# A change to a kernel

A Trainium2 kernel in raw Bass. Each change is traced through the code before it is run; then its result is given, and at the end why.

## The kernel

This version passes the check below. Parts that the changes do not touch are left out, as marked.

~~~python
from contextlib import ExitStack
import concourse.bass as bass
from concourse import mybir
F32 = mybir.dt.float32
BF16 = mybir.dt.bfloat16
U32 = mybir.dt.uint32
I32 = mybir.dt.int32
ALU = mybir.AluOpType
ACT = mybir.ActivationFunctionType
AX = mybir.AxisListType.X
P = 128
B, SEQ, D = 8, 256, 256
TILES = B * SEQ // P
SPARE = 4
KC = D // P
CTX = 77
H, HD, PAD = 16, 16, 32
HC = H // 4
VW = HD + 1
MEM, SH, SD_ = 64, 4, 64
SVW = SD_ + 1
# ... lines 22 to 29 left out
PACKS = {
# ... lines 31 to 35 left out
                ("ff2", FF // P * D)],
    "L1_xattn": [(w + n, c) for n in "12" for w, c in (("wq", KC * H * PAD), ("wk", KC * H * PAD),
# ... lines 38 to 44 stand in the diff
    "L3_ffn": [("cn1", KC * D), ("cn2", KC * 128), ("cn3", 64), ("cn4", 1), ("gc1", KC * 128), ("gc2", 64),
               ("gc3", 1)],
}
ROWS = {
    "L0_attn": [("v1", SH * SVW), ("b1", HID), ("b2", D)],
    "L0_xattn": [("bv", H * VW), ("bo", D)],
    "L0_ffn": [("rb", E_ROUTED)],
# ... lines 52 to 70 stand in the diff
def Bag(**things):
    return type("Bag", (), things)
def places(fields):
    at, out = 0, {}
# ... lines 75 to 80 left out
class SignalPool:
# ... lines 82 to 88 left out
    def lanes(self, name, n):
        sems = self.sems.setdefault(name, [])
        while len(sems) < n:
            sems.append(self.ctx.enter_context(self.nc.semaphore(f"{name}_{len(sems)}")))
        self.raised.setdefault(name, [0, 0])
        return sems
class Signals:
    def __init__(self, pool, stage, trips, lanes, ahead=(), **per):
        self.stage, self.trips, self.lanes, self.per = stage, trips, lanes, per
        at = {n: pool.called(stage, n) for n in per}
        self.sems = {n: pool.lanes(at[n], lanes) for n in per}
        self.before = [(sem, value) for n in ("done", "zT") if n in pool.sems
                       for sem, value in zip(pool.sems[n], pool.raised[n]) if value]
        self.base = {n: list(pool.raised[at[n]]) for n in per}
        for n, k in per.items():
            for lane in range(lanes):
                pool.raised[at[n]][lane] += trips * k + (n in ahead)
        self.ends = [pool.raised["done"][lane] for lane in (0, 1)]
    def up(self, name, lane=0):
        return self.sems[name][lane], 1
    def at(self, name, lane, trip, n):
        k = self.per[name]
        assert n <= k, (self.stage, name, n, k)
        return self.sems[name][lane], trip * k + (self.base[name][lane] + n)
class Chain:
    def __init__(self, eng, sig, lane, trip):
        self.eng, self.sig, self.lane, self.trip, self.n = eng, sig, lane, trip, 0
    def link(self, ins):
        self.n += 1
        ins.then_inc(*self.sig.up("dve_step", self.lane))
        self.eng.wait_ge(*self.sig.at("dve_step", self.lane, self.trip, self.n))
# ... lines 120 to 124 left out
class Carve:
    def __init__(self, tensor, size):
        self.tensor, self.size, self.at = tensor, size, 0
    def take(self, *shape, dt=None):
        n = 1
        for s in shape:
            n *= s
        words = n if dt is None else (n + 1) // 2
        ap = self.tensor[:, self.at:self.at + words]
        self.at += words
        assert self.at <= self.size, (self.at, self.size)
        if dt is not None:
            ap = ap.bitcast(dt)
        if len(shape) == 2:
            ap = ap.rearrange("p (a b) -> p a b", a=shape[0])
        if len(shape) == 3:
            ap = ap.rearrange("p (a b c) -> p a b c", a=shape[0], b=shape[1])
        return ap
def enter(k, eng, sig):
    for sem, value in sig.before:
        eng.wait_ge(sem, value)
    sem, value = k.loaded[sig.stage]
    if value:
        eng.wait_ge(sem, value)
def hold(k, eng, name):
    eng.sem_inc(k.held[name], 1)
# ... lines 151 to 156 left out
def w_of(k, stage, name, rows=None):
    at, n = k.pack[stage][name]
    ap = k.slot[stage][:, at:at + n]
    return ap if rows is None else ap.rearrange("p (r n) -> p r n", r=rows)
def row_of(k, stage, name):
    at, n = k.rows[stage][name]
    return k.rowslot[stage][0:1, at:at + n]
def spread_of(k, stage, name):
    at, n = k.spread[stage][name]
    return k.slot[stage][:, at:at + n]
def col_of(k, name, c=0, parts=P):
    at, _ = k.colpos[name]
    return k.cols[0:parts, at + c:at + c + 1]
def scalar_of(k, name, parts=P):
# ... lines 171 to 173 left out
    at, n = k.maskpos[name]
    return k.masks[:, at:at + n]
RSQRT_STEPS = 10
# ... lines 177 to 180 left out
    for _ in range(3):
# ... lines 182 to 184 left out
def layernorm(k, ch, src, dst, st):
    v = k.nc.vector
    for t in (0, 1):
        ins = v.bn_stats(st[:, 6 * t:6 * t + 6], src[:, t, :])
# ... lines 189 to 191 left out
        ins = v.bn_aggr(st[:, 12 + 2 * t:14 + 2 * t], st[:, 6 * t:6 * t + 6])
# ... lines 193 to 195 left out
    for t in (0, 1):
        ins = v.tensor_scalar(dst[:, t, :], src[:, t, :], st[:, 12 + 2 * t:13 + 2 * t], st[:, 18 + t:19 + t],
                              ALU.subtract, ALU.mult)
# ... lines 199 to 207 stand in the diff
    hold(k, dve, "vector")
    for t in (0, 1):
        k.nc.vector.bn_stats(k.stats[:, bass.ds((tile + t) * 6, 6)], k.xs[:, bass.ds(tile + t, 1), :].squeeze(1))
def norms_vector(k, dve, s):
    v = k.nc.vector
    ch = Chain(dve, s.sig, 0, 0)
    hold(k, dve, "vector")
# ... lines 215 to 221 stand in the diff
    ch.link(ins)
    ch.link(v.tensor_scalar(k.var, k.norm[:, 0:TILES, 1:2].rearrange("p t o -> p (t o)"), LN_EPS, None, ALU.add))
    rsqrt(k, ch.link, k.rstd[:, 0:TILES], k.var, k.newton)
    ch.close()
def ln_apply(k, trip, lane, lanes, dst):
    x, tiles = x_of(k, trip, lane, lanes), bass.ts(trip * lanes + lane, 2)
    norm, rstd = k.norm[:, tiles, :], k.rstd[:, tiles]
    for t in (0, 1):
        ins = k.nc.vector.tensor_scalar(dst[:, t, :], x[:, t, :], norm[:, t, 0:1], rstd[:, t:t + 1], ALU.subtract,
                                        ALU.mult)
# ... lines 232 to 241 left out
def later_z_vector(k, dve, sig, bufs, trip):
    for lane, buf in enumerate(bufs):
        dve.wait_ge(*sig.at("zT_ps", lane, trip, 1))
# ... lines 245 to 252 left out
def products(k, out, pairs, row=None, start=True):
    n = len(pairs) + (row is not None)
    for i, (lhsT, rhs) in enumerate(pairs):
        ins = k.nc.tensor.matmul(out, lhsT, rhs, start=start and i == 0, stop=i == n - 1)
    if row is not None:
        ins = k.nc.tensor.matmul(out, k.ones[0:1, 0:out.shape[0]], row, start=False, stop=True)
    return ins
def proj_feature(k, out, w, src, cols, n):
    return products(k, out, [(w[:, c, cols:cols + n], src[:, c, :]) for c in range(KC)])
def proj_token(k, out, src, t, w, row=None, kc=KC):
    return products(k, out, [(src[:, c, t:t + P], w[:, c, :]) for c in range(kc)], row)
# ... lines 264 to 266 left out
    return Bag(p=p, rounds=SELF if kind == "self" else CROSS, causal=kind == "self", width=width,
               ones=width < PAD, vw=width + (width < PAD), nk=P if kind == "self" else CTX, scale=scale, topk=topk)
# ... lines 269 to 277 left out
    buf.qT = c.take(HC, SEQ)
    buf.kT = c.take(HC, 4 * (SEQ if a.causal else CTX))
# ... lines 280 to 282 left out
    buf.raw = c.take(HC, P)
    buf.o = c.take(2, H * a.width)
    if a.width == HD:
        buf.oT = buf.raw.rearrange("p c q -> p (c q)").rearrange("p (c q) -> p c q", c=H * HD // P)
    else:
        buf.oT = c.take(H * a.width // P, SEQ)
    buf.m, buf.rec, buf.sums = c.take(H), c.take(H), c.take(H)
    if a.topk:
        buf.left = c.take(4, 512)
        buf.top = c.take(H, 4 * 8)
def place(a, r, c, i):
    chunks, nkb = a.rounds[r][1:]
    return (c, i) if nkb == 1 else (2 * (c - chunks[0]) + i // 2, i % 2 * nkb)
def scores_tensor(k, pe, sig, lane, trip, a, buf, r, banks_):
    t, chunks, nkb = a.rounds[r]
# ... lines 298 to 303 left out
    for b in banks_:
# ... lines 305 to 309 left out
        keys = cut(buf.kT[:, c, :], head=4)[:, h0:h0 + n, 0:nkb * a.nk]
# ... lines 311 to 314 left out
        ins = k.nc.tensor.matmul(out, buf.qT[:, c, t * P:(t + 1) * P], keys, start=not a.causal, stop=True,
                                 skip_group_check=a.causal)
    return ins
def half_views(k, lane, a, buf, r, lo):
    t, chunks, nkb = a.rounds[r]
# ... lines 320 to 324 left out
    s_ps, s_sb, at = half_views(k, lane, a, buf, r, lo)
# ... lines 326 to 329 left out
    left, top = half_views(k, lane, a, Bag(s=buf.left), r, lo)[1], buf.top[:, at, :]
# ... lines 331 to 345 left out
    s_ps, s_sb, at = half_views(k, lane, a, buf, r, lo)
# ... lines 347 to 353 left out
    s_ps, left, _ = half_views(k, lane, a, Bag(s=buf.left), r, lo)
# ... lines 355 to 359 left out
    s_ps, s_sb, at = half_views(k, lane, a, buf, r, lo)
# ... lines 361 to 365 left out
        ins = k.nc.scalar.activation(s_sb[:, h, :], s_ps[:, h, :], ACT.Exp, scale=a.scale, bias=m)
    ins.then_inc(*sig.up("prob", lane))
def probs_scalar(k, act, sig, lane, trip, a, buf, r, half, lo):
    _, s_sb, _ = half_views(k, lane, a, buf, r, lo)
    act.wait_ge(*sig.at(a.p + "s_sb", lane, trip, 2 * r + half + 1))
    k.nc.scalar.activation(s_sb, s_sb, ACT.Exp, scale=a.scale).then_inc(*sig.up(a.p + "prob", lane))
# ... lines 372 to 377 left out
    t, chunks, nkb = a.rounds[r]
# ... lines 379 to 394 left out
    t, chunks, nkb = a.rounds[r]
# ... lines 396 to 405 left out
    t, chunks, nkb = a.rounds[r]
# ... lines 407 to 420 left out
    t, chunks, nkb = a.rounds[r]
    at, n = chunks[0], len(chunks)
# ... lines 423 to 428 left out
        ins = k.nc.tensor.transpose(bank(k, lane, 1)[:, c * P:(c + 1) * P], buf.raw[:, c, :], k.ident[:, :])
# ... lines 430 to 432 left out
    t, chunks, nkb = a.rounds[r]
    at, n = 4 * chunks[0], 4 * len(chunks)
    e = a.width
    rec = buf.rec[:, 0:n]
# ... lines 437 to 447 left out
def attention_tensor(k, pe, sig, trip, a, bufs, after_first=None):
    for lane, r, before, other, turned in attention_units(a):
# ... lines 450 to 455 left out
            scores_tensor(k, pe, sig, lane, trip, a, buf, r, (2, 3)).then_inc(*sig.up(a.p + "s_ps", lane))
# ... lines 457 to 463 left out
            scores_tensor(k, pe, sig, lane, trip, a, buf, r, (1,)).then_inc(*sig.up(a.p + "s_ps", lane))
def attention_scalar(k, act, sig, trip, a, bufs, after_first=None):
    for lane, r, before, other, turned in attention_units(a):
# ... lines 467 to 482 left out
def attention_vector(k, dve, sig, trip, chains, a, bufs, after_first=None, lane_done=None):
    for lane, r, before, other, turned in attention_units(a):
        ch, buf = chains[lane], bufs[lane]
# ... lines 486 to 516 left out
def out_tensor(k, pe, sig, lane, trip, a, buf, w, row, kc=KC):
    pe.wait_ge(*sig.at(a.p + "oT", lane, trip, 1))
    for t in (0, 1):
        ins = proj_token(k, bank(k, lane, 0)[:, t * D:(t + 1) * D], buf.oT, t * P, w, row, kc)
    ins.then_inc(*sig.up("out_ps", lane))
def residual_vector(k, dve, sig, lane, trip, i=0):
# ... lines 523 to 527 left out
def zT_tensor(k, pe, sig, trip, bufs, at=1):
    for lane, buf in enumerate(bufs):
        pe.wait_ge(*sig.at("z", lane, trip, 1))
        transpose_z_tensor(k, pe, sig, lane, trip, buf.z, bank(k, lane, at)).then_inc(*sig.up("zT_ps", lane))
def zT_scalar(k, act, sig, trip, bufs, at=1):
# ... lines 533 to 539 left out
    for _ in range(lanes):
        bufs.append(Bag(z=c.take(2, D), zT=c.take(KC, SEQ), st=c.take(22)))
    return c, bufs
def cross_qkv_tensor(k, pe, sig, lane, trip, a, buf, stage, n=""):
# ... lines 544 to 547 left out
    wq, wk, wv = (w_of(k, stage, w + n, KC) for w in ("wq", "wk", "wv"))
# ... lines 549 to 557 left out
        ins = k.nc.scalar.activation(buf.qT[:, c, :], bank(k, lane, c // 2)[:, c % 2 * SEQ:(c % 2 + 1) * SEQ],
                                     ACT.Identity, bias=col_of(k, bq, c))
# ... lines 560 to 563 left out
    at, _ = k.colpos[bk]
# ... lines 565 to 568 left out
    v.tensor_copy(buf.v[0:CTX, 0, :], bank(k, lane, 3)[0:CTX, 0:H * VW]).then_inc(*sig.up(a.p + "kv", lane))
def keys_vector(k, dve, sig, bufs):
    for buf in bufs:
        ins = k.nc.vector.memset(buf.kT, 0.0)
# ... lines 573 to 578 left out
def xattn_plan(k, stage, topk):
    a = attention("cross", topk=topk)
    c, bufs = lane_buffers(k)
    for buf in bufs:
        buf.ctxT = c.take(KC, CTX)
        attention_buffers(c, a, buf)
    more = {"kept": 2} if topk else {}
    norms = norms_plan(k, stage)
    sig = Signals(k.signals, stage, B // 2, 2, AHEAD, z=1, zT_ps=1, zT=1, ctx=1, qkv_ps=1, q=1, kv=1, oT_ps=1, oT=1,
                  out_ps=1, done=1, dve_step=k.steps[stage], **attention_signals(a), **more)
    return Bag(norms=norms, a=a, bufs=bufs, sig=sig, stage=stage)
def xattn_tensor(k, pe, s):
    enter(k, pe, s.sig)
    zT_tensor(k, pe, s.sig, 0, s.bufs)
    with pe.Fori(0, s.sig.trips) as trip:
        cross_qkv_tensor(k, pe, s.sig, 0, trip, s.a, s.bufs[0], s.stage)
        second = lambda: cross_qkv_tensor(k, pe, s.sig, 1, trip, s.a, s.bufs[1], s.stage)
        if not s.a.topk:
            second()
        attention_tensor(k, pe, s.sig, trip, s.a, s.bufs, second if s.a.topk else None)
        for lane, buf in enumerate(s.bufs):
            oT_tensor(k, pe, s.sig, lane, trip, s.a, buf)
        zT_tensor(k, pe, s.sig, trip + 1, s.bufs)
        for lane, buf in enumerate(s.bufs):
            out_tensor(k, pe, s.sig, lane, trip, s.a, buf, w_of(k, s.stage, "wo", KC), row_of(k, s.stage, "bo"))
def xattn_scalar(k, act, s):
    enter(k, act, s.sig)
    zT_scalar(k, act, s.sig, 0, s.bufs)
    with act.Fori(0, s.sig.trips) as trip:
        q_scalar(k, act, s.sig, 0, trip, s.a, s.bufs[0], s.stage + "_bq")
        second = lambda: q_scalar(k, act, s.sig, 1, trip, s.a, s.bufs[1], s.stage + "_bq")
        if not s.a.topk:
            second()
        attention_scalar(k, act, s.sig, trip, s.a, s.bufs, second if s.a.topk else None)
        for lane, buf in enumerate(s.bufs):
            oT_scalar(k, act, s.sig, lane, trip, s.a, buf)
        zT_scalar(k, act, s.sig, trip + 1, s.bufs)
def xattn_vector(k, dve, s):
    enter(k, dve, s.sig)
    norms_vector(k, dve, s.norms)
    first_z_vector(k, s.sig, s.bufs)
    keys_vector(k, dve, s.norms.keys, s.bufs)
    with dve.Fori(0, s.sig.trips) as trip:
        chains = [Chain(dve, s.sig, lane, trip) for lane in (0, 1)]
        for lane in (0, 1):
            stats_vector(k, dve, s.sig, lane, trip)
        cross_kv_vector(k, dve, s.sig, 0, trip, s.a, s.bufs[0], s.stage + "_bk")
        second = lambda: cross_kv_vector(k, dve, s.sig, 1, trip, s.a, s.bufs[1], s.stage + "_bk")
        if not s.a.topk:
            second()
        attention_vector(k, dve, s.sig, trip, chains, s.a, s.bufs, second if s.a.topk else None)
        later_z_vector(k, dve, s.sig, s.bufs, trip)
        for lane, buf in enumerate(s.bufs):
            residual_vector(k, dve, s.sig, lane, trip)
        for ch in chains:
            ch.close()
def xattn_gpsimd(k, pool, s):
    enter(k, pool, s.sig)
    with pool.Fori(0, s.sig.trips) as trip:
        for lane, buf in enumerate(s.bufs):
            context_gpsimd(k, pool, s.sig, lane, trip, buf)
# ... lines 640 to 1613 left out
GROUPS = NH1 // 4
# ... lines 1615 to 1719 left out
def L2_attn_scalar(k, act, s):
    sig, a = s.sig, k.nc.scalar.activation
    enter(k, act, sig)
    with act.Fori(0, sig.trips) as trip:
        for lane, buf in enumerate(s.bufs):
            act.wait_ge(*sig.at("zT_ps", lane, trip, 1))
            a(buf.zT.rearrange("p c t -> p (c t)"), k.ps[:, 3 * lane, :], ACT.Copy).then_inc(*sig.up("zT", lane))
        for lane, buf in enumerate(s.bufs):
            for g in range(GROUPS):
                act.wait_ge(*sig.at("s_ps", lane, trip, g + 1))
# ... lines 1730 to 1733 left out
                a(s.prob[:, g % 2], k.ps[:, 3 * (g % 2):3 * (g % 2) + 3, :], ACT.Exp, scale=NH1 ** -0.5)\
                    .then_inc(*sig.up("prob", lane))
# ... lines 1736 to 1742 left out
def L2_attn_vector(k, dve, s):
# ... lines 1744 to 1750 left out
    with dve.Fori(0, sig.trips) as trip:
# ... lines 1752 to 1756 left out
        for lane, buf in enumerate(s.bufs):
# ... lines 1758 to 1761 left out
            v.tensor_copy(buf.v1[:, :, :, 0:1],
                          k.ps[:, 3 * lane + 1, 0:2 * NH1].rearrange("p (t h o) -> p t h o", t=2, o=1))\
                .then_inc(*sig.up("kv", lane))
# ... lines 1765 to 1769 left out
            split_vector(k, ch.link, qkm, buf.rest[0:NH1], buf.parts[0:NH1]).then_inc(*sig.up("parts", lane))
        for lane, buf in enumerate(s.bufs):
            for pair in range(GROUPS // 2):
# ... lines 1773 to 1775 left out
                v.tensor_copy(buf.raw[:, 2 * pair:2 * pair + 2, :].rearrange("p g t -> p (g t)"),
                              k.ps[:, 6 + pair % 2, :]).then_inc(*sig.up("raw", lane))
        for lane, buf in enumerate(s.bufs):
            ch = chains[lane]
            out, sums, rec = (buf.oT[0:NH1, i, :] for i in range(3))
            dve.wait_ge(*s.moved.at("heads", lane, trip, 2 * 4 * 16))
            ch.link(v.reciprocal(rec, sums))
            v.tensor_tensor(out, out, rec, ALU.mult).then_inc(*sig.up("oT", lane))
        for lane, buf in enumerate(s.bufs):
            ch = chains[lane]
            x = x_of(k, trip, lane)
            dve.wait_ge(*sig.at("out_ps", lane, trip, 1))
            v.tensor_tensor(x, x, k.ps[:, lane, :].rearrange("p (t d) -> p t d", t=2), ALU.add)\
                .then_inc(*sig.up("done", lane))
# ... lines 1790 to 1795 stand in the diff
    buf.seT, buf.norm, buf.slots = c.take(KC, SLOTS), c.take(3 * SC), w_of(k, "L2_ffn", "slots", SC)
    buf.ex = c.take(SC, SEQ)
# ... lines 1798 to 1803 left out
    norms = norms_plan(k, "L2_ffn")
# ... lines 1805 to 1841 left out
def combined_tensor(k, pe, s, e):
# ... lines 1843 to 1847 left out
    ins.then_inc(*s.sig.up("out_ps"))
def slot_zT_tensor(k, pe, s, f, first):
# ... lines 1850 to 1853 left out
    transpose_z_tensor(k, pe, s.sig, 0, f, s.buf.zn, k.ps[:, 0, :]).then_inc(*s.sig.up("zT_ps"))
# ... lines 1855 to 2289 left out
def L3_ffn_scalar(k, act, s):
    sig, a = s.sig, k.nc.scalar.activation
    enter(k, act, sig)
    with act.Fori(0, sig.trips) as trip:
        def net(i):
            for lane, buf in enumerate(s.bufs):
# ... lines 2296 to 2301 left out
                elif i == 2:
                    ins = a(buf.g2b[0:64, :], g[0:64, 8:9].broadcast_to([64, P]), ACT.Gelu,
                            bias=col_of(k, "L3_ffn_gb2", 0, 64))
# ... lines 2305 to 2308 left out
        for i in range(CYCLES):
            for lane, buf in enumerate(s.bufs):
                act.wait_ge(*sig.at("oT_ps", lane, trip, i + 1))
                a(buf.zT.rearrange("p c t -> p (c t)"), bank(k, lane, 0), ACT.Copy).then_inc(*sig.up("oT", lane))
            if i == 0:
                net(1)
            for lane, buf in enumerate(s.bufs):
                act.wait_ge(*sig.at("hid_ps", lane, trip, 3 * i + 1))
                for c in range(KC):
                    ins = a(buf.h1[:, c, :], bank(k, lane, 1)[:, c * SEQ:(c + 1) * SEQ], ACT.Gelu,
                            bias=col_of(k, "L3_ffn_cb1", c))
# ... lines 2320 to 2372 left out
def store_sync(k, sp, s, out):
    with sp.Fori(0, s.sig.trips) as trip:
        for lane in (0, 1):
            sp.wait_ge(*s.sig.at("done", lane, trip, 1))
            sp.dma_start(out[bass.ts(trip * 2 + lane, 2), :, :].rearrange("t p d -> p t d"), x_of(k, trip, lane))\
                .then_inc(s.sig.sems["stored"][lane], 16)
# ... lines 2379 to 2385 stand in the diff
    with ctx:
        sb = lambda name, shape, dt=F32: ctx.enter_context(nc.sbuf_tensor(name, shape, dt))
        k = Bag(nc=nc, pack={}, rows={}, spread={}, slot={}, rowslot={}, loaded={}, steps=STEPS)
        sizes = {}
        for st in STAGES:
            k.pack[st], n = places(PACKS[st])
            _, m = places(ROWS[st])
# ... lines 2393 to 2407 left out
        k.norm, k.stats = sb("norm", [P, TILES + SPARE, 2]), sb("stats", [P, (SPARE + TILES) * 6])
        k.rstd = sb("rstd", [P, TILES + SPARE])[:, :]
# ... lines 2410 to 2415 stand in the diff
        k.cols = sb("cols", [P, n])
        k.scalars = sb("scalars", [P, len(SCALARS)])
# ... lines 2418 to 2427 left out
        sem = lambda name: ctx.enter_context(nc.semaphore(name))
# ... lines 2429 to 2441 left out
        s["L0_ffn"] = experts_plan(k)
        s["L1_attn"] = block_plan(k)
# ... lines 2444 to 2456 stand in the diff
        block = ctx.enter_context(nc.Block())
        @block.sync
        def _(sp):
            def load(st):
                i = STAGES.index(st)
                if i >= 2:
                    sig = last[STAGES[i - 2]]
                    for lane in range(2):
                        sp.wait_ge(sig.sems["done"][lane], sig.ends[lane])
                n, m, _ = sizes[st]
                sem, _ = k.loaded[st]
                if n:
                    sp.dma_start(k.slot[st][:, 0:n], a["w_" + st][:, :]).then_inc(sem, 16)
                if m:
# ... lines 2471 to 2477 stand in the diff
            sp.dma_start(buf0.zT_all[:, :, B * SEQ:B * SEQ + MEM], a["memT"].rearrange("(c p) t -> p c t", p=P))\
                .then_inc(k.mem_loaded, 16)
            sp.dma_start(buf0.z_all[0:MEM, TILES * D:(TILES + 1) * D], a["mem"][:, :]).then_inc(k.mem_loaded, 16)
            for tile, name in constants:
                dst = tile[:, :, :] if name == "ctxT" else tile[:, :]
                src = a[name].rearrange("(c p) t -> p c t", p=P) if name == "ctxT" else a[name][:, :]
                sp.dma_start(dst, src).then_inc(const_loaded, 16)
            sp.dma_start(k.earlier, a["earlier"].broadcast_to([P, 64])).then_inc(const_loaded, 16)
            sp.dma_start(k.scalars[:, :], a["scalars"].broadcast_to([P, len(SCALARS)])).then_inc(const_loaded, 16)
            sp.dma_start(k.fp8_bias, a["fp8_bias"].unsqueeze(0).broadcast_to([P, D])).then_inc(const_loaded, 16)
# ... lines 2488 to 2494 left out
        def _(pool):
            pool.wait_ge(const_loaded, n_const)
# ... lines 2497 to 2503 stand in the diff
            pe.wait_ge(const_loaded, n_const)
            L0_attn_tensor(k, pe, s["L0_attn"])
            xattn_tensor(k, pe, s["L0_xattn"])
            L0_ffn_tensor(k, pe, s["L0_ffn"])
            L1_attn_tensor(k, pe, s["L1_attn"])
# ... lines 2509 to 2515 stand in the diff
            L3_ffn_tensor(k, pe, s["L3_ffn"])
        @block.scalar
        def _(act):
# ... lines 2519 to 2521 left out
            L0_ffn_scalar(k, act, s["L0_ffn"])
            L1_attn_scalar(k, act, s["L1_attn"])
# ... lines 2524 to 2530 stand in the diff
            L3_ffn_scalar(k, act, s["L3_ffn"])
        @block.vector
        def _(dve):
            L0_attn_vector(k, dve, s["L0_attn"], x_loaded, const_loaded, n_const)
            xattn_vector(k, dve, s["L0_xattn"])
            L0_ffn_vector(k, dve, s["L0_ffn"])
            L1_attn_vector(k, dve, s["L1_attn"])
# ... lines 2538 to 2544 stand in the diff
            L3_ffn_vector(k, dve, s["L3_ffn"])
ARENA = 27300
def layouts(i):
# ... lines 2548 to 2550 left out
    def chunks(w):
        n = w.shape[0] // P
        return w.reshape(n, P, -1).transpose(1, 0, 2).reshape(P, -1)
    def padded(w):
# ... lines 2555 to 2560 stand in the diff
        return out.reshape(w.shape[0], heads * (e + 1))
    def with_ones(b, heads, e):
        out = np.ones((heads, e + 1), f32)
        out[:, 0:e] = b.reshape(heads, e)
        return out.reshape(-1)
# ... lines 2566 to 2572 left out
    def put(st, **w):
        parts = [w[n] for n, _ in PACKS[st]]
        for (n, c), p in zip(PACKS[st], parts):
            assert p.shape == (P, c), (st, n, p.shape, c)
        if parts:
            a["w_" + st] = np.ascontiguousarray(np.concatenate(parts, 1), f32)
    def put_rows(st, **r):
        parts = [r[n].reshape(-1) for n, _ in ROWS[st]]
        for (n, c), p in zip(ROWS[st], parts):
            assert p.shape == (c,), (st, n, p.shape, c)
        a["r_" + st] = np.ascontiguousarray(np.concatenate(parts)[None], f32)
    st = "L0_attn"
    put(st, wq=chunks(g(st, "wq").T), wk=chunks(g(st, "wk").T), wv=chunks(widened(g(st, "wv").T, SH, SD_)),
# ... lines 2586 to 2595 stand in the diff
    put_rows(st, rb=g(st, "router_b"))
    st = "L1_attn"
    put(st, wq=chunks(padded(heads(g(st, "q_proj")))), wk=chunks(padded(heads(g(st, "k_proj")))),
        wv=chunks(widened(heads(g(st, "v_proj")), H, HD)), ff1=chunks(g(st, "ff1_w")), ff2=chunks(g(st, "ff2_w")))
# ... lines 2600 to 2617 left out
    wf, wv = np.zeros((H, HD, H, 2, HD), f32), np.zeros((H, HD, H, HD), f32)
# ... lines 2619 to 2621 left out
    put_rows(st, bf=np.tile(fb, 2 * H), bv=np.tile(fb, H), fcb=g(st, "fc_b"))
# ... lines 2623 to 2625 left out
    col = lambda b: b.reshape(-1, P).T
    pad_col = lambda b: col(padded(b.reshape(1, D)).reshape(-1))
    c = {"L0_attn_b1": col(i["L0_attn_b1"]), "L1_attn_bq": pad_col(i["L1_attn_q_bias"]),
         "L1_attn_bk": pad_col(i["L1_attn_k_bias"]), "L1_attn_ff1b": col(i["L1_attn_ff1_b"]),
         "L1_xattn_bo1": col(i["L1_xattn_bo1"]), "L2_ffn_gx": col(i["L2_ffn_gamma_x"]),
         "L2_ffn_gs": col(i["L2_ffn_gamma_slot"]), "L3_attn_g": col(i["L3_attn_gamma"]),
# ... lines 2632 to 2640 stand in the diff
        b = i["L3_ffn_" + src]
        c["L3_ffn_" + n] = low(b[:, None]) if b.shape[0] < P else col(b)
# ... lines 2643 to 2649 left out
    a["fp8_bias"] = i["L1_ffn_bias"]
    a["x"] = i["x"].reshape(TILES, P, D)
# ... lines 2652 to 2657 stand in the diff
    r, q = np.arange(P)[:, None], np.arange(P)[None, :]
    seen, all_, m = q <= r, np.ones((P, P), bool), np.arange(MEM)[None, :]
# ... lines 2660 to 2676 left out
~~~

## The check

Each version is built for the chip and then run in the instruction-level simulator with its race detector on. The run must end, and the outputs must be finite and agree with the reference within bounds. A version can fail by a data race, a semaphore race, a deadlock, NaN or inf, wrong values, a read of memory that it has not written, or a refusal by the build. The simulator fills memory that was never written with NaN and refuses most reads of bytes that still belong to an earlier tile.

## Change 1, to the kernel above

~~~diff
--- before.py
+++ after.py
@@ -38,7 +38,7 @@
                                                        ("wv", KC * H * VW), ("wo", KC * D))],
     "L1_ffn": [],
     "L2_attn": [("wqkv", KC * 3 * NH1), ("wout", D)],
-    "L2_xattn": [("wq", KC * H * PAD), ("wk", KC * H * PAD), ("wv", KC * H * VW), ("wo", KC * D)],
+    "L2_xattn": [("wq", KC * D), ("wk", KC * D), ("wv", KC * D), ("wo", KC * D)],
     "L2_ffn": [("slots", SLOTS // P * D), ("w1", KC * E_SLOT_HID), ("w2", E_SLOT_HID // P * D)],
     "L3_attn": [("wa", KC * D), ("wb", KC * D), ("wc", KC * D)],
     "L3_xattn": [("wf", KC * H * PAD), ("wv", KC * D), ("fc", 4 * D)],
@@ -52,19 +52,19 @@
     "L1_attn": [("bv", H * VW), ("ff2b", D)],
     "L1_xattn": [("bv1", H * VW), ("bv2", H * VW), ("bo2", D)],
     "L1_ffn": [], "L2_attn": [],
-    "L2_xattn": [("bv", H * VW), ("bo", D)],
+    "L2_xattn": [],
     "L2_ffn": [], "L3_attn": [],
     "L3_xattn": [("bf", H * PAD), ("bv", D), ("fcb", D)],
     "L3_ffn": [],
 }
-SPREAD = {"L1_attn": ["ln1_g", "ln1_b", "ln2_g", "ln2_b"]}
+SPREAD = {"L1_attn": ["ln1_g", "ln1_b", "ln2_g", "ln2_b"], "L2_xattn": ["bv", "bo"]}
 STAGES = list(PACKS)
 COLS = [("L0_attn_b1", 8), ("L0_xattn_bq", HC), ("L0_xattn_bk", HC), ("L1_attn_bq", HC), ("L1_attn_bk", HC),
         ("L1_attn_ff1b", 4), ("L1_xattn_bq1", HC), ("L1_xattn_bk1", HC), ("L1_xattn_bo1", KC),
-        ("L1_xattn_bq2", HC), ("L1_xattn_bk2", HC), ("L2_xattn_bq", HC), ("L2_xattn_bk", HC),
+        ("L1_xattn_bq2", HC), ("L1_xattn_bk2", HC), ("L2_xattn_bq", KC), ("L2_xattn_bk", KC),
         ("L2_ffn_gx", KC), ("L2_ffn_gs", KC), ("L3_attn_ba", KC), ("L3_attn_bb", KC), ("L3_attn_bc", KC),
         ("L3_attn_g", KC), ("L3_attn_be", KC), ("L3_attn_h0", KC), ("L3_ffn_cb1", KC), ("L3_ffn_cb2", 1),
-        ("L3_ffn_cb3", 1), ("L3_ffn_gb1", 1), ("L3_ffn_gb2", 1), ("sign", 1), ("mean", 1), ("one", 1)]
+        ("L3_ffn_cb3", 1), ("L3_ffn_gb1", 1), ("L3_ffn_gb2", 1), ("sign", 1), ("mean", 1), ("one", 1), ("halves", 2)]
 SCALARS = ["alpha", "theta", "s_in", "s_k", "cn_b4", "gc_b3", "ar"]
 MASKS = [("self", 512), ("keyA", 512), ("keyC", 512), ("swa0", 2 * (MEM + P)), ("swa1", 512),
          ("swam", 2 * MEM)]
@@ -199,9 +199,9 @@
     return ins
 def norms_plan(k, stage):
     narrow_heads = "xattn" in stage or stage == "L1_attn"
-    return Bag(sig=Signals(k.signals, stage, 1, 1, dve_step=3 + RSQRT_STEPS),
-               keys=Signals(k.signals, stage, 1, 1, zeros=1) if narrow_heads else None,
-               fresh=TILES if stage == "L0_attn" else 2 if stage == "L3_attn" else 4)
+    fresh = {"L0_attn": TILES, "L3_attn": 2, "L2_ffn": 0}.get(stage, 4)
+    return Bag(sig=Signals(k.signals, stage, 1, 1, dve_step=2 + (fresh > 0) + RSQRT_STEPS),
+               keys=Signals(k.signals, stage, 1, 1, zeros=1) if narrow_heads else None, fresh=fresh)
 def stats_vector(k, dve, sig, lane, trip, lanes=2):
     tile = trip * (2 * lanes) + (2 * lane + SPARE - 2 * lanes)
     dve.wait_ge(*sig.at("done", lane, trip, 0))
@@ -215,7 +215,10 @@
     of = lambda t: k.stats[:, 6 * (SPARE + t):6 * (SPARE + t + 1)]
     for t in range(TILES - s.fresh, TILES):
         ins = v.bn_stats(of(t), k.xs[:, SPARE + t, :])
-    ch.link(ins)
+    if s.fresh:
+        ch.link(ins)
+    else:
+        dve.wait_ge(*k.stats_ready)
     hold(k, dve, "vector")
     for t in range(TILES):
         ins = v.bn_aggr(k.norm[:, t, :], of(t))
@@ -1790,6 +1793,262 @@
             ch.close()
 SC = SLOTS // P
 SH_HALF = SLOTS // 2
+LO, HI = 0, 4
+def turned_plan(k, st):
+    c = Carve(k.arena, k.arena_size)
+    s = Bag(stage=st, z=c.take(2, D), zT=c.take(KC, SEQ), qT=[c.take(KC, SEQ) for _ in (0, 1)],
+            kT=[c.take(KC, 2 * CTX) for _ in (0, 1)], v=[c.take(H, VW) for _ in (0, 1)], m=c.take(2, 4, 4),
+            rest=c.take(2, 4, 4), parts=c.take(2, 4, PAD, dt=BF16), mT=c.take(SEQ, dt=BF16), prob=c.take(4, 4 * SEQ),
+            raw=c.take(4, SEQ), rec=c.take(2, H), o=c.take(2, D), oT=c.take(KC, SEQ), norms=norms_plan(k, st))
+    s.sig = Signals(k.signals, st, B, 1, z=1, zT_ps=1, zT=1, kv_ps=1, kv=1, q_ps=1, q=1, s_ps=2, top=2, part=4,
+                    mT_ps=1, mT=1, t_ps=2, prob=2, o_ps=2, raw=2, back_ps=1, rec=1, o=1, oT_ps=1, oT=1, out_ps=1,
+                    biased=1, done=1, stats=1)
+    k.stats_ready = s.sig.at("stats", 0, B - 1, 1)
+    return s
+def after(eng, s, name, n, i=1):
+    if n >= 0:
+        eng.wait_ge(*s.sig.at(name, 0, n, i))
+def group(i):
+    return slice(PAD * i, PAD * (i + 1))
+def x_at(k, n):
+    return k.xs[:, SPARE + 2 * n:SPARE + 2 * n + 2, :]
+def pair_scores_tensor(k, pe, s, n, t):
+    qT, kT = s.qT[n % 2], s.kT[n % 2]
+    if t == 0:
+        after(pe, s, "q", n)
+        after(pe, s, "kv", n)
+        after(pe, s, "prob", n - 1, 2)
+    else:
+        after(pe, s, "top", n, 1)
+    for c in range(KC):
+        for i in range(4):
+            ins = k.nc.tensor.matmul(k.ps[:, HI + i, c * 2 * CTX:(c + 1) * 2 * CTX],
+                                     qT[group(i), c, t * P:(t + 1) * P], kT[group(i), c, :], start=True, stop=True,
+                                     skip_group_check=True)
+    ins.then_inc(*s.sig.up("s_ps"))
+def pair_tops_vector(k, dve, s, n, t):
+    after(dve, s, "s_ps", n, t + 1)
+    k.nc.vector.tensor_reduce(s.m[:, t], k.ps[:, HI:HI + 4, 0:4 * CTX].rearrange("p i (j f) -> p i j f", j=4), AX,
+                              ALU.max).then_inc(*s.sig.up("top"))
+def tops_split_vector(k, dve, s, n):
+    v = k.nc.vector
+    part = lambda i: s.parts[:, :, :, i:12:3]
+    after(dve, s, "top", n, 2)
+    v.tensor_copy(part(0), s.m).then_inc(*s.sig.up("part"))
+    after(dve, s, "part", n, 1)
+    v.tensor_tensor(s.rest, s.m, part(0), ALU.subtract).then_inc(*s.sig.up("part"))
+    after(dve, s, "part", n, 2)
+    v.tensor_copy(part(1), s.rest).then_inc(*s.sig.up("part"))
+    after(dve, s, "part", n, 3)
+    v.tensor_tensor(part(2), s.rest, part(1), ALU.subtract).then_inc(*s.sig.up("part"))
+def tops_turn_tensor(k, pe, s, n, b):
+    after(pe, s, "part", n, 4)
+    after(pe, s, "zT", n + 1 if n + 1 < B else n)
+    out = k.ps[:, b, 0:P].bitcast(BF16)
+    for t in (0, 1):
+        ins = k.nc.tensor.transpose(out[:, t * P:(t + 1) * P], s.parts[:, t].rearrange("p i r -> p (i r)"),
+                                    k.identb[:, :])
+    ins.then_inc(*s.sig.up("mT_ps"))
+def tops_turned_scalar(k, act, s, n, b):
+    after(act, s, "mT_ps", n)
+    k.nc.scalar.activation(s.mT, k.ps[:, b, 0:P].bitcast(BF16), ACT.Copy).then_inc(*s.sig.up("mT"))
+def turned_scores_tensor(k, pe, s, n, c):
+    qT, kT = s.qT[n % 2], s.kT[n % 2]
+    if c == 0:
+        after(pe, s, "mT", n)
+    else:
+        after(pe, s, "prob", n, 1)
+    for ab in (0, 1):
+        j, at = 2 * c + ab, slice(ab * SEQ, (ab + 1) * SEQ)
+        for i in range(4):
+            k.nc.tensor.matmul(k.ps[0:CTX, HI + i, at], k.pick[group(i), j * P:j * P + CTX], s.mT[group(i), :],
+                               start=True, stop=False, skip_group_check=True)
+        for i in range(4):
+            ins = k.nc.tensor.matmul(k.ps[0:CTX, HI + i, at], kT[group(i), c, ab * CTX:(ab + 1) * CTX],
+                                     qT[group(i), c, :], start=False, stop=True, skip_group_check=True)
+    ins.then_inc(*s.sig.up("t_ps"))
+def turned_probs_scalar(k, act, s, n, c):
+    after(act, s, "t_ps", n, c + 1)
+    k.nc.scalar.activation(s.prob[0:CTX, :, c * 512:(c + 1) * 512], k.ps[0:CTX, HI:HI + 4, :], ACT.Exp, scale=0.25)\
+        .then_inc(*s.sig.up("prob"))
+def pair_outputs_tensor(k, pe, s, n, c):
+    after(pe, s, "prob", n, c + 1)
+    after(pe, s, "o", n - 1)
+    for j in (2 * c, 2 * c + 1):
+        for i in range(4):
+            ins = k.nc.tensor.matmul(k.ps[PAD * i:PAD * i + VW, LO + c, j % 2 * SEQ:(j % 2 + 1) * SEQ],
+                                     s.v[n % 2][0:CTX, 4 * j + i, :], s.prob[0:CTX, i, j * SEQ:(j + 1) * SEQ],
+                                     start=True, stop=True, skip_group_check=True)
+    ins.then_inc(*s.sig.up("o_ps"))
+def pair_raw_scalar(k, act, s, n, c):
+    after(act, s, "o_ps", n, c + 1)
+    k.nc.scalar.activation(s.raw[:, 2 * c:2 * c + 2, :].rearrange("p j q -> p (j q)"), k.ps[:, LO + c, :], ACT.Copy)\
+        .then_inc(*s.sig.up("raw"))
+def pair_back_tensor(k, pe, s, n):
+    after(pe, s, "raw", n, 2)
+    for t in (0, 1):
+        for j in range(4):
+            ins = k.nc.tensor.transpose(k.ps[:, LO + t, j * P:(j + 1) * P], s.raw[:, j, t * P:(t + 1) * P],
+                                        k.ident[:, :])
+    ins.then_inc(*s.sig.up("back_ps"))
+def pair_mean_vector(k, dve, s, n):
+    v = k.nc.vector
+    back = k.ps[:, LO:LO + 2, :].rearrange("p t (h e) -> p t h e", e=PAD)
+    after(dve, s, "back_ps", n)
+    v.reciprocal(s.rec, back[:, :, :, HD]).then_inc(*s.sig.up("rec"))
+    after(dve, s, "rec", n)
+    v.tensor_tensor(s.o.rearrange("p t (h e) -> p t h e", e=HD), back[:, :, :, 0:HD],
+                    s.rec.unsqueeze(3).broadcast_to([P, 2, H, HD]), ALU.mult).then_inc(*s.sig.up("o"))
+def turn_tensor(k, src, out):
+    for c in range(KC):
+        for t in (0, 1):
+            ins = k.nc.tensor.transpose(out[:, (2 * c + t) * P:(2 * c + t + 1) * P], src[:, t, c * P:(c + 1) * P],
+                                        k.ident[:, :])
+    return ins
+def context_kv_tensor(k, pe, s, n, b):
+    ctxT = k.ctxT[:, :, n * CTX:(n + 1) * CTX]
+    after(pe, s, "done", n - 3)
+    for c in range(KC):
+        proj_feature(k, k.ps[:, b, c * P:c * P + CTX], w_of(k, s.stage, "wk", KC), ctxT, c * P, P)
+    products(k, k.ps[0:CTX, b, 256:512], [(ctxT[:, d, :], w_of(k, s.stage, "wv", KC)[:, d, :]) for d in range(KC)])\
+        .then_inc(*s.sig.up("kv_ps"))
+def context_kv_vector(k, dve, s, n, b):
+    v = k.nc.vector
+    kT = s.kT[n % 2]
+    after(dve, s, "kv_ps", n)
+    hold(k, dve, "vector")
+    for c in range(KC):
+        for ab in (0, 1):
+            v.tensor_scalar(kT[:, c, ab * CTX:(ab + 1) * CTX], k.ps[:, b, c * P:c * P + CTX],
+                            col_of(k, s.stage + "_bk", c), col_of(k, "halves", ab), ALU.add, ALU.mult)
+    v.tensor_tensor(s.v[n % 2][0:CTX, :, 0:HD], k.ps[0:CTX, b, 256:512].rearrange("p (h e) -> p h e", h=H),
+                    spread_of(k, s.stage, "bv")[0:CTX].rearrange("p (h e) -> p h e", h=H), ALU.add)\
+        .then_inc(*s.sig.up("kv"))
+def query_tensor(k, pe, s, n, b):
+    after(pe, s, "zT", n)
+    after(pe, s, "mT", n - 1)
+    for c in range(KC):
+        ins = proj_feature(k, k.ps[:, b, c * SEQ:(c + 1) * SEQ], w_of(k, s.stage, "wq", KC), s.zT, c * P, P)
+    ins.then_inc(*s.sig.up("q_ps"))
+def query_scalar(k, act, s, n, b):
+    after(act, s, "q_ps", n)
+    for c in range(KC):
+        ins = k.nc.scalar.activation(s.qT[n % 2][:, c, :], k.ps[:, b, c * SEQ:(c + 1) * SEQ], ACT.Identity,
+                                     bias=col_of(k, s.stage + "_bq", c))
+    ins.then_inc(*s.sig.up("q"))
+def turned_z_tensor(k, pe, s, n, b):
+    after(pe, s, "z", n)
+    after(pe, s, "q", n - 1)
+    turn_tensor(k, s.z, k.ps[:, b, :]).then_inc(*s.sig.up("zT_ps"))
+def turned_z_scalar(k, act, s, n, b):
+    after(act, s, "zT_ps", n)
+    k.nc.scalar.activation(s.zT.rearrange("p c t -> p (c t)"), k.ps[:, b, :], ACT.Copy).then_inc(*s.sig.up("zT"))
+def turned_z_vector(k, dve, s, n):
+    after(dve, s, "zT_ps", n - 1)
+    hold(k, dve, "vector")
+    for t in (0, 1):
+        ins = k.nc.vector.tensor_scalar(s.z[:, t, :], k.xs[:, SPARE + 2 * n + t, :], k.norm[:, 2 * n + t, 0:1],
+                                        k.rstd[:, 2 * n + t:2 * n + t + 1], ALU.subtract, ALU.mult)
+    ins.then_inc(*s.sig.up("z"))
+def turned_done_vector(k, dve, s, n, b):
+    x = x_at(k, n)
+    after(dve, s, "out_ps", n)
+    after(dve, s, "biased", n)
+    k.nc.vector.tensor_tensor(x, x, k.ps[:, b, :].rearrange("p (t d) -> p t d", t=2), ALU.add)\
+        .then_inc(*s.sig.up("done"))
+    after(dve, s, "done", n)
+    hold(k, dve, "vector")
+    for t in (0, 1):
+        ins = k.nc.vector.bn_stats(k.stats[:, 6 * (SPARE + 2 * n + t):6 * (SPARE + 2 * n + t + 1)],
+                                   k.xs[:, SPARE + 2 * n + t, :])
+    ins.then_inc(*s.sig.up("stats"))
+def L2_xattn_tensor(k, pe, s):
+    enter(k, pe, s.sig)
+    turned_z_tensor(k, pe, s, 0, 3)
+    context_kv_tensor(k, pe, s, 0, 2)
+    query_tensor(k, pe, s, 0, 3)
+    for n in range(B + 1):
+        if n < B:
+            pair_scores_tensor(k, pe, s, n, 0)
+        if n:
+            pair_outputs_tensor(k, pe, s, n - 1, 1)
+        if n + 1 < B:
+            turned_z_tensor(k, pe, s, n + 1, 3)
+        if n < B:
+            pair_scores_tensor(k, pe, s, n, 1)
+        if n + 1 < B:
+            context_kv_tensor(k, pe, s, n + 1, 2)
+        if n:
+            pair_back_tensor(k, pe, s, n - 1)
+        if n < B:
+            tops_turn_tensor(k, pe, s, n, 3)
+            turned_scores_tensor(k, pe, s, n, 0)
+        if n:
+            after(pe, s, "o", n - 1)
+            after(pe, s, "kv", min(n + 1, B - 1))
+            turn_tensor(k, s.o, k.ps[:, 2, :]).then_inc(*s.sig.up("oT_ps"))
+        if n + 1 < B:
+            query_tensor(k, pe, s, n + 1, 3)
+        if n < B:
+            turned_scores_tensor(k, pe, s, n, 1)
+        if n:
+            after(pe, s, "oT", n - 1)
+            for t in (0, 1):
+                ins = proj_token(k, k.ps[:, 2, t * D:(t + 1) * D], s.oT, t * P, w_of(k, s.stage, "wo", KC))
+            ins.then_inc(*s.sig.up("out_ps"))
+        if n < B:
+            pair_outputs_tensor(k, pe, s, n, 0)
+def L2_xattn_scalar(k, act, s):
+    enter(k, act, s.sig)
+    turned_z_scalar(k, act, s, 0, 3)
+    query_scalar(k, act, s, 0, 3)
+    for n in range(B + 1):
+        if n:
+            pair_raw_scalar(k, act, s, n - 1, 1)
+        if n + 1 < B:
+            turned_z_scalar(k, act, s, n + 1, 3)
+        if n < B:
+            tops_turned_scalar(k, act, s, n, 3)
+            turned_probs_scalar(k, act, s, n, 0)
+        if n:
+            after(act, s, "oT_ps", n - 1)
+            k.nc.scalar.activation(s.oT.rearrange("p c t -> p (c t)"), k.ps[:, 2, :], ACT.Copy)\
+                .then_inc(*s.sig.up("oT"))
+        if n + 1 < B:
+            query_scalar(k, act, s, n + 1, 3)
+        if n < B:
+            turned_probs_scalar(k, act, s, n, 1)
+            pair_raw_scalar(k, act, s, n, 0)
+def L2_xattn_vector(k, dve, s):
+    v = k.nc.vector
+    enter(k, dve, s.sig)
+    v.memset(s.parts, 0.0)
+    for n in (0, 1):
+        v.memset(s.v[n][:, :, HD:VW], 1.0)
+    norms_vector(k, dve, s.norms)
+    turned_z_vector(k, dve, s, 0)
+    context_kv_vector(k, dve, s, 0, 2)
+    turned_z_vector(k, dve, s, 1)
+    for n in range(B + 1):
+        if n < B:
+            pair_tops_vector(k, dve, s, n, 0)
+            pair_tops_vector(k, dve, s, n, 1)
+            tops_split_vector(k, dve, s, n)
+        if n + 1 < B:
+            context_kv_vector(k, dve, s, n + 1, 2)
+        if n:
+            pair_mean_vector(k, dve, s, n - 1)
+        if n + 2 < B:
+            turned_z_vector(k, dve, s, n + 2)
+        if n:
+            turned_done_vector(k, dve, s, n - 1, 2)
+def L2_xattn_gpsimd(k, pool, s):
+    enter(k, pool, s.sig)
+    for n in range(B):
+        x = x_at(k, n)
+        after(pool, s, "z", n)
+        k.nc.gpsimd.tensor_tensor(x, x, spread_of(k, s.stage, "bo").unsqueeze(1).broadcast_to([P, 2, D]), ALU.add)\
+            .then_inc(*s.sig.up("biased"))
 def slots_plan(k):
     c, bufs = lane_buffers(k, 1)
     buf = bufs[0]
@@ -2379,7 +2638,7 @@
     for lane in (0, 1):
         sp.wait_ge(*s.sig.at("stored", lane, s.sig.trips - 1, 16))
 STEPS = dict(window_mem=2, window=4, grad_mem=4, grad=3, update=2, memory=2, L0_xattn=34, L0_ffn=20, L1_attn=42,
-             L1_xattn=15, fp8_prep=26, L1_ffn=11, L2_attn=9, L2_xattn=6, slots_prep=13, L2_ffn=16, L3_attn=21, L3_xattn=6,
+             L1_xattn=15, fp8_prep=26, L1_ffn=11, L2_attn=9, slots_prep=13, L2_ffn=16, L3_attn=21, L3_xattn=6,
              L3_ffn=7)
 def build(nc, a):
     ctx = ExitStack()
@@ -2410,6 +2669,7 @@
         k.var, k.newton = (sb(n, [P, TILES])[:, :] for n in ("var", "newton"))
         k.ctxT = sb("ctxT", [P, KC, B * CTX])
         k.ident, k.identb = sb("ident", [P, P]), sb("identb", [P, P], BF16)
+        k.pick = sb("pick", [P, 4 * P], BF16)
         k.maskpos, n = places(MASKS)
         k.masks = sb("masks", [P, n], BF16)
         k.colpos, n = places(COLS)
@@ -2444,13 +2704,13 @@
         s["L1_xattn"] = two_attentions_plan(k)
         s["L1_ffn"] = fp8_plan(k)
         s["L2_attn"] = width_one_plan(k)
-        s["L2_xattn"] = xattn_plan(k, "L2_xattn", False)
+        s["L2_xattn"] = turned_plan(k, "L2_xattn")
         s["L2_ffn"] = slots_plan(k)
         s["L3_attn"] = scan_plan(k)
         s["L3_xattn"] = features_plan(k)
         s["L3_ffn"] = coupling_plan(k)
         last = {st: (s[st].memory if st == "L0_attn" else s[st].sig) for st in STAGES}
-        constants = [(k.ctxT, "ctxT"), (k.ident, "ident"), (k.identb, "identb"), (k.masks, "masks"), (k.cols, "cols"),
+        constants = [(k.ctxT, "ctxT"), (k.ident, "ident"), (k.identb, "identb"), (k.pick, "pick"), (k.masks, "masks"), (k.cols, "cols"),
                      (k.ones, "ones"), (k.fp8_kernel_t, "fp8_kernel")]
         n_const = 16 * (len(constants) + 3)
         buf0 = s["L0_attn"].buf
@@ -2471,7 +2731,7 @@
                     sp.dma_start(k.rowslot[st][0:1, row_start[st]:row_start[st] + m], a["r_" + st][:, :])\
                         .then_inc(sem, 16)
                 for name in SPREAD.get(st, []):
-                    sp.dma_start(spread_of(k, st, name), a["L1_attn_" + name].unsqueeze(0).broadcast_to([P, D]))\
+                    sp.dma_start(spread_of(k, st, name), a[st + "_" + name].unsqueeze(0).broadcast_to([P, D]))\
                         .then_inc(sem, 16)
             sp.dma_start(k.xs[:, SPARE:SPARE + TILES, :], a["x"].rearrange("t p d -> p t d")).then_inc(x_loaded, 16)
             load("L0_attn")
@@ -2497,7 +2757,7 @@
             L0_attn_gpsimd(k, pool, s["L0_attn"])
             xattn_gpsimd(k, pool, s["L0_xattn"])
             xattn_gpsimd(k, pool, s["L1_xattn"])
-            xattn_gpsimd(k, pool, s["L2_xattn"])
+            L2_xattn_gpsimd(k, pool, s["L2_xattn"])
             xattn_gpsimd(k, pool, s["L3_xattn"])
         @block.tensor
         def _(pe):
@@ -2509,7 +2769,7 @@
             L1_xattn_tensor(k, pe, s["L1_xattn"])
             L1_ffn_tensor(k, pe, s["L1_ffn"])
             L2_attn_tensor(k, pe, s["L2_attn"])
-            xattn_tensor(k, pe, s["L2_xattn"])
+            L2_xattn_tensor(k, pe, s["L2_xattn"])
             L2_ffn_tensor(k, pe, s["L2_ffn"])
             L3_attn_tensor(k, pe, s["L3_attn"])
             L3_xattn_tensor(k, pe, s["L3_xattn"])
@@ -2524,7 +2784,7 @@
             L1_xattn_scalar(k, act, s["L1_xattn"])
             L1_ffn_scalar(k, act, s["L1_ffn"])
             L2_attn_scalar(k, act, s["L2_attn"])
-            xattn_scalar(k, act, s["L2_xattn"])
+            L2_xattn_scalar(k, act, s["L2_xattn"])
             L2_ffn_scalar(k, act, s["L2_ffn"])
             L3_attn_scalar(k, act, s["L3_attn"])
             L3_xattn_scalar(k, act, s["L3_xattn"])
@@ -2538,7 +2798,7 @@
             L1_xattn_vector(k, dve, s["L1_xattn"])
             L1_ffn_vector(k, dve, s["L1_ffn"])
             L2_attn_vector(k, dve, s["L2_attn"])
-            xattn_vector(k, dve, s["L2_xattn"])
+            L2_xattn_vector(k, dve, s["L2_xattn"])
             L2_ffn_vector(k, dve, s["L2_ffn"])
             L3_attn_vector(k, dve, s["L3_attn"])
             L3_xattn_vector(k, dve, s["L3_xattn"])
@@ -2555,6 +2815,8 @@
         out = np.zeros((w.shape[0], H, PAD), f32)
         out[:, :, 0:HD] = w.reshape(w.shape[0], H, HD)
         return out.reshape(w.shape[0], H * PAD)
+    def paired(w):
+        return w.reshape(-1, KC, 2, 4, HD).transpose(0, 1, 3, 2, 4).reshape(-1, D)
     def widened(w, heads, e):
         out = np.zeros((w.shape[0], heads, e + 1), f32)
         out[:, :, 0:e] = w.reshape(w.shape[0], heads, e)
@@ -2586,10 +2848,14 @@
         wo=chunks(g(st, "wo").T), lin1=chunks(g(st, "lin1").T), lin2=chunks(g(st, "lin2").T),
         w1T=chunks(g(st, "w1").T), w2T=chunks(g(st, "w2").T), w2=chunks(g(st, "w2")))
     put_rows(st, v1=with_ones(np.zeros(D, f32), SH, SD_), b1=g(st, "b1"), b2=g(st, "b2"))
-    for st in ("L0_xattn", "L2_xattn"):
-        put(st, wq=chunks(padded(g(st, "Wq").T)), wk=chunks(padded(g(st, "Wk").T)),
-            wv=chunks(widened(g(st, "Wv").T, H, HD)), wo=chunks(g(st, "Wo").T))
-        put_rows(st, bv=with_ones(g(st, "bv"), H, HD), bo=g(st, "bo"))
+    st = "L0_xattn"
+    put(st, wq=chunks(padded(g(st, "Wq").T)), wk=chunks(padded(g(st, "Wk").T)),
+        wv=chunks(widened(g(st, "Wv").T, H, HD)), wo=chunks(g(st, "Wo").T))
+    put_rows(st, bv=with_ones(g(st, "bv"), H, HD), bo=g(st, "bo"))
+    st = "L2_xattn"
+    put(st, wq=chunks(paired(g(st, "Wq").T)), wk=chunks(paired(g(st, "Wk").T)), wv=chunks(g(st, "Wv").T),
+        wo=chunks(g(st, "Wo").T))
+    a["L2_xattn_bv"], a["L2_xattn_bo"] = g(st, "bv"), g(st, "bo")
     st = "L0_ffn"
     up = lambda n: np.concatenate([chunks(w) for w in list(g(st, "routed_" + n)) + list(g(st, "shared_" + n))], 1)
     put(st, router=chunks(g(st, "router_w")), w1=up("w1"), w3=up("w3"), w2=up("w2"))
@@ -2632,9 +2898,11 @@
          "L3_attn_be": col(i["L3_attn_beta"]), "L3_attn_h0": col(i["L3_attn_h0"]),
          "sign": np.where(np.arange(P) % PAD < HD, 1.0, -1.0)[:, None], "mean": np.full((P, 1), 1.0 / SEQ),
          "one": np.ones((P, 1))}
-    for n in ("L0_xattn_bq", "L0_xattn_bk", "L1_xattn_bq1", "L1_xattn_bk1", "L1_xattn_bq2", "L1_xattn_bk2",
-              "L2_xattn_bq", "L2_xattn_bk"):
+    for n in ("L0_xattn_bq", "L0_xattn_bk", "L1_xattn_bq1", "L1_xattn_bk1", "L1_xattn_bq2", "L1_xattn_bk2"):
         c[n] = pad_col(i[n])
+    for n in ("L2_xattn_bq", "L2_xattn_bk"):
+        c[n] = col(paired(i[n].reshape(1, D)).reshape(-1))
+    c["halves"] = (np.arange(P)[:, None] // HD % 2 == np.arange(2)[None, :]).astype(f32)
     for n in ("ba", "bb", "bc"):
         c["L3_attn_" + n] = col(i["L3_attn_" + n])
     for n, src in (("cb1", "cn_b1"), ("cb2", "cn_b2"), ("cb3", "cn_b3"), ("gb1", "gc_b1"), ("gb2", "gc_b2")):
@@ -2652,6 +2920,8 @@
     a["ctxT"] = np.ascontiguousarray(i["ctx_1024"].reshape(B * CTX, D).T)
     a["mem"], a["memT"] = i["L0_attn_mem"], np.ascontiguousarray(i["L0_attn_mem"].T)
     a["ident"] = np.eye(P, dtype=f32)
+    pick = -(np.arange(P)[:, None, None] % PAD // 3 == np.arange(4)[None, :, None]).astype(f32)
+    a["pick"] = np.ascontiguousarray(np.broadcast_to(pick, (P, 4, P)).reshape(P, 4 * P)).astype(bf16)
     a["identb"] = np.eye(P).astype(bf16)
     a["ones"] = np.ones((1, SEQ), f32)
     a["earlier"] = np.tril(np.ones((8, 8), f32), -1).reshape(1, 64)
~~~

### Trace

1. Hunks in order.
 - PACKS: the `L2_xattn` weights become `KC * D` each; its ROWS are emptied and SPREAD gains `bv`, `bo`. COLS `bq`/`bk` shrink to KC, and `halves` (2 columns) is new.
 - `norms_plan`/`norms_vector`: `fresh` is 0 for `L2_ffn`, with `dve_step` counted to match and a wait on `k.stats_ready`.
 - New L2_xattn stage: arena buffers, PSUM banks 0-1 (LO), 2, 3 and 4-7 (HI), and one-lane semaphores over B = 8 trips.
 - STEPS drops `L2_xattn`. `k.pick` is added as a tensor and a constant. The plan is swapped.
 - The SPREAD load takes its name from the stage. Four engine calls are swapped.
 - Host: `paired`, the weight layout, `halves`, `pick`.

2. Layout. `paired` puts feature (c, ab, i, e) at row 32i + 16ab + e of chunk c, which is head 8c + 4ab + i = 4j + i with j = 2c + ab. `halves` tests `arange // HD % 2 == ab`, so `kT[:, c, ab*CTX...]` keeps the right 16 rows of each group of 32. `pair_scores_tensor` writes columns c*154 + ab*77 + f, and the reduce reads "(j f)" with j = 4. These agree. `wv`, `bv` and `wo` keep natural order, and `pair_back_tensor` lands at j*128 + 32i + e, read as h = 4j + i. Natural order again.

3. Is the maximum subtracted correctly? `part(i)` is `i:12:3`, so row 3j + part of group i; `pick` is -1 where `row % 32 // 3 == j`. Rows 12-31 give 4 or more and match nothing, and `v.memset(s.parts, 0.0)` wrote them. The waits of `norms_vector`'s chain come between that memset and the first `part(0)` write. Three bf16 parts rebuild the fp32 maximum closely. Scale 0.25 = 16^-0.5. Correct.

4. Accumulation flags. In `turned_scores_tensor`, bank HI+i half ab gets pick with `start=True`, then kT with `start=False`. The start for ab = 1 clears the whole bank's bits, but ab = 0 has finished adding. The Trainium skill's PSUM page says only bits are cleared, not data. Row tile i only ever writes bank HI+i, so the page's warning on two row tiles in one bank does not apply. `pair_outputs_tensor` uses column tiles in one bank, each quadrant with its own start and no adding. Sound.

5. Are partitions 32i+17..32i+31 of banks 0 and 1 read unwritten by `pair_raw_scalar`? `VW` is 17, so these outputs skip them. L2_attn's `v.tensor_tensor(x, x, k.ps[:, lane, :]...)` consumed all of banks 0 and 1 as finite data on all partitions, and later `pair_back_tensor` fills them. The bytes are stale but finite, and the transpose sends them to columns e = 17..31, which `back[:, :, :, 0:HD]` and `HD` = 16 never read.

6. Bank 3. zT(n+1) waits `q` n. tops(n) waits `zT` n+1, or zT 7 at n = 7, where `pair_scores_tensor(7, 0)` has already waited `q` 7. query(n+1) waits `zT` n+1 and `mT` n. Every overwrite follows its reader.

7. Bank 2. context(m) waits `done` m-3: at m = 3 that is done 0, the last reader of out(0). At m = 1 and 2 the wait is skipped; the earlier contents are context(0) and context(1), and the scores wait `kv` 0 and `kv` 1 first. The o turn waits `kv` min(n+1, 7). At n = 7 no context runs and the earlier contents are out(5), read by done(5); DVE performs done(5) before the mean that raises `o` 6, and the turn waits `o` 6. The Trainium skill calls VectorE strict FIFO, and `turned_done_vector` waits on its own `done` before going on. Ordered.

8. Banks 4-7: scores(n,0) waits `prob` n-1 at 2, scores(n,1) waits `top` 1, turned(n,0) waits `mT`, which follows part 4 and so `top` 2, and turned(n,1) waits `prob` 1. Banks 0-1: outputs wait `o` n-1, and back waits `raw` 2. All are covered.

9. SBUF reuse. `kT`/`v` of n+1 overwrite n-1 after `kv_ps` n+1; PE issued outputs(n-1,1) before that context, and the skill says matmuls complete in program order. `prob` half 1 of n is written after `t_ps` 2, behind outputs(n-1,1). `parts` of n+1 waits on s_ps(n+1), behind the turn of n. `o` waits `back_ps` n, behind the turn of o(n-1). `z` waits `zT_ps` n-1. For x, GpSimd waits `z` n and `done` waits `biased` n.

10. Deadlock at n = 0, 1 and 8. n = 0: PE scores, zT(1) on z1 (DVE issued z0, kv0, z1 beforehand), scores, context(1), tops on part 4 and zT 1. ACT gives zT 1, mT, prob 1; PE query(1), turned 1, outputs 0. n = 1: ACT raw(0,1) lets back(0) go; DVE splits, kv(2), mean(0), z(3) on zT_ps 2, then done(0) on out_ps 0. n = 8: outputs(7,1), raw, back, mean, oT, out, done(7). No cycle. Every declared count is met: z 2+6 = 8, `s_ps` 16, `part` 32, `raw` 16.

11. `norms_vector`: fresh 4 needs links 1+1+1+10 = 13, fresh 0 needs 12; both equal `2 + (fresh > 0) + RSQRT_STEPS`. `stats_ready` is base + 8 and the stage raises `stats` eight times, covering all 16 tiles.

12. `norms_plan` still makes `keys` with `zeros=1` for L2_xattn, while the new vector program never calls `keys_vector`. The pool's count for that name runs one ahead. Does a later stage wait on it? Only an xattn stage after this one could, namely L3_xattn. Whether it calls `keys_vector`, and how `called` names the semaphore, are left out. If both go the bad way the stage hangs; the printed lines do not show it.

13. Space and operands. The arena takes about 9,700 of 27,300 words. `pick` adds 1 KiB per partition; no total can be formed. GpSimd touches only SBUF. Row starts 0/32/64/96 are legal per the skill, and bf16 `mT` is read from PSUM, which is allowed at any dtype. `pick` sits in `constants`, so `n_const` follows. `load` indexes `done` lanes 0 and 1; `lanes` returns the shared list, which already holds both.

14. Weighing. Banks, buffers, counts and arithmetic close. The riskiest new access is bank 2 at n = 7, closed by `after(pe, s, "o", n - 1)` behind done(5). The unraised `zeros` is the one open point, as a possible hang in L3_xattn. The forecast is a pass.

Verdict before the run: it passes the check (chance of passing: 69 in 100).

### Result

The version deadlocked.

~~~text
DeadlockException: Deadlock detected!
simulate(): machine quiescent with 40 timeline(s) still parked — deadlock:
  core 0 I-12308: parked on SemWait { wait: SyncWait { sync_type: semaphore, id: 128, ant_name: Some("of_stage_2_0"), wait_mode: sem_ge_imm, wait_value: Some(1382), wait_reg: None }, receive_overhead_ns: 7 }
  core 0 I-180: parked on SemWait { wait: SyncWait { sync_type: semaphore, id: 100, ant_name: Some("done_0"), wait_mode: sem_ge_imm, wait_value: Some(63), wait_reg: None }, receive_overhead_ns: 0 }
  core 0 I-4661: parked on SemWait { wait: SyncWait { sync_type: semaphore, id: 111, ant_name: Some("of_stage_0_0"), wait_mode: sem_ge_imm, wait_value: Some(23), wait_reg: None }, receive_overhead_ns: 29 }
~~~

## Trying a fix

Step 12 found it. The parked waits on `of_stage_2_0` (1382) and `of_stage_0_0` (23) suggest pooled names, so `zeros` likely shares one with L2_ffn or later stages too; `done_0` (63) likely waits behind them. Naming is left out. The repair can stop reserving the unraised count.

~~~diff
--- before.py
+++ after.py
@@ -199,5 +199,5 @@
     return ins
 def norms_plan(k, stage):
-    narrow_heads = "xattn" in stage or stage == "L1_attn"
+    narrow_heads = stage in ("L0_xattn", "L1_xattn", "L3_xattn", "L1_attn")
     fresh = {"L0_attn": TILES, "L3_attn": 2, "L2_ffn": 0}.get(stage, 4)
     return Bag(sig=Signals(k.signals, stage, 1, 1, dve_step=2 + (fresh > 0) + RSQRT_STEPS),
~~~

Without `keys`, L2_xattn declares only counts that its programs raise, so later bases match the increments. The other stages keep their `zeros`. If names are given out in order, the signals of L2_xattn move by one place, which no printed line depends on. A mismatch in a left-out line, or a race in L2_ffn that the hang hid, remains possible. Every printed count of the new stage closes, so a pass is likely. Chance of passing: 80 in 100.

The patched version passed the check.

The run confirms that dropping the unraised `zeros` booking ends the deadlock; the patched version was not run on a chip. The patch cures the miscount, removes no wait and gives up nothing of the change. How `called` maps names stands in left-out lines and was guessed from the semaphore names in the messages; these name no stage. The printed lines show no other booking left without a raiser.

## Why change 1 failed

The rule is in `Signals.__init__`: `pool.raised[at[n]][lane] += trips * k + (n in ahead)` books increments when the plan is built, and a later user of that semaphore takes its `base` from the total. Before the change, `xattn_vector` called `keys_vector` with `s.norms.keys` (the raise itself is in left-out lines), so the booking for L2_xattn was raised. `L2_xattn_vector` has no such call, so a later user of that semaphore waits for one increment more than comes. A chip would hang too (not run): the Trainium skill's page "Debugging Trainium Hangs" lists unsatisfiable semaphore waits as a cause.

The trace in hindsight. Step 12 found the place but left it open, and assumed that "Only an xattn stage after this one could" wait on the semaphore. The printed `at = {n: pool.called(stage, n) for n in per}`, with `raised` kept per mapped name and `base` read from it, lets one semaphore serve different names and stages, so nothing printed limits the shortfall to xattn stages. A booked increment with no raiser should have ranked as the leading fault, not as an aside.

Step 10 is false where it says "Every declared count is met": the `keys` Signals declares `zeros=1`, and no call in `L2_xattn_vector` raises it. Its search for a cycle covered only the new stage's own waits, while such a shortfall can show in a later stage that reuses the semaphore. Step 14 repeats the slip in "Banks, buffers, counts and arithmetic close." The arena sum in step 13 (9,704 words) and the 13 and 12 links in step 11 hold on recount.

To carry over. When a stage is rewritten in a kernel that books semaphore increments at plan time, match every count booked by a `Signals` made for that stage, also in helpers such as `norms_plan`, to instructions that still raise it in full. A shortfall carries into every later user of the same semaphore.
